# A change to a kernel

A Trainium2 kernel in raw Bass. Each change is traced through the code before it is run; then its result is given, and at the end why.

## The inputs

From the reference program:

~~~python
kernel_name = 'mk_conv_preact_d1_conv_nchw512_r2_c320a2'
_drawn_inputs = setup_inputs
def setup_inputs(seed: int=0):
    np.random.seed(seed)
    _w = jnp.asarray
    def _rec_inputs():
        import jax
        import jax.numpy as jnp
        _gk = jax.random.key(seed)
        x = -9.26e-05 + 0.9999 * jax.random.normal(jax.random.fold_in(_gk, 1), (32, 256, 48, 48), jnp.float32)
        return x
    x = _rec_inputs()
    def _L0_conv_setup():
        import jax, jax.numpy as jnp
        import numpy as np
        K = 3
        M = 4
        key = jax.random.key(seed)
        ks = jax.random.split(key, 10)
        N, C, H, W = (32, 256, 48, 48)
        Cm = C // M
        P = 256
        sc = 0.05
        x = jax.random.normal(ks[0], (N, C, H, W), jnp.float32)
        Wc = jax.random.normal(ks[1], (Cm, C), jnp.float32) * sc
        bc = jax.random.normal(ks[2], (Cm,), jnp.float32) * sc
        Wkk = jax.random.normal(ks[3], (K * K,), jnp.float32) * sc
        bkk = jax.random.normal(ks[4], (K * K,), jnp.float32) * sc
        Wck = jax.random.normal(ks[5], (Cm, 2), jnp.float32) * sc
        bck = jax.random.normal(ks[6], (Cm,), jnp.float32) * sc
        b_ad = jax.random.normal(ks[7], (Cm,), jnp.float32) * sc
        Wf = jax.random.normal(ks[8], (P, Cm), jnp.float32) * sc
        bf = jax.random.normal(ks[9], (P,), jnp.float32) * sc
        return {'x': x, 'Wc': Wc, 'bc': bc, 'Wkk': Wkk, 'bkk': bkk, 'Wck': Wck, 'bck': bck, 'b_ad': b_ad, 'Wf': Wf, 'bf': bf}
    _L0_conv_all = _L0_conv_setup()
    _L0_conv_in = {k: v for k, v in _L0_conv_all.items() if k in ('Wc', 'bc', 'Wkk', 'bkk', 'Wck', 'bck', 'b_ad', 'Wf', 'bf')}
    del _L0_conv_all
    return {'x': x, 'L0_conv_Wc': _L0_conv_in['Wc'], 'L0_conv_bc': _L0_conv_in['bc'], 'L0_conv_Wkk': _L0_conv_in['Wkk'], 'L0_conv_bkk': _L0_conv_in['bkk'], 'L0_conv_Wck': _L0_conv_in['Wck'], 'L0_conv_bck': _L0_conv_in['bck'], 'L0_conv_b_ad': _L0_conv_in['b_ad'], 'L0_conv_Wf': _L0_conv_in['Wf'], 'L0_conv_bf': _L0_conv_in['bf']}
def setup_inputs(seed=0):
    import zlib
    import numpy as np
    out = dict(_drawn_inputs(seed))
    spreads = {}
    factors = {'L0_conv_bc': 4.168,
     'L0_conv_Wkk': 64.0,
     'L0_conv_bkk': 8.0,
     'L0_conv_b_ad': 8.0,
     'L0_conv_bf': 4.329}
    for name, (base, spread) in spreads.items():
        noise = np.random.default_rng([zlib.crc32(name.encode()), seed]).standard_normal(out[name].shape)
        drawn = base * np.exp(spread * noise) if base else spread * noise
        out[name] = jnp.asarray(drawn.astype(out[name].dtype))
    for name, factor in factors.items():
        out[name] = (out[name] * factor).astype(out[name].dtype)
    return out
~~~

## The kernel

This version passes the check below. Parts that the changes do not touch are left out, as marked.

~~~python
from contextlib import ExitStack
import numpy as np
import concourse.bass as bass
import concourse.mybir as mybir
from concourse.alu_op_type import AluOpType as ALU
ACT = mybir.ActivationFunctionType
F32 = mybir.dt.float32
F16 = mybir.dt.float16
BF16 = mybir.dt.bfloat16
I32 = mybir.dt.int32
AX = mybir.AxisListType
P = 128
HALVES = 2
SIDE = 48
PIX = SIDE * SIDE
C = P * HALVES
CM = 64
K = 3
TAPS = K * K
TERMS = 3
BLOCK = SIDE // K
GROUP = 8
EPS = 1e-5
HROWS = SIDE // 2
HPIX = HROWS * SIDE
CHUNKS = 3
CROWS = HROWS // CHUNKS
CPIX = CROWS * SIDE
MAIN_ROWS = 10
MAIN = MAIN_ROWS * SIDE
REST_ROWS = HROWS - 2 * MAIN_ROWS
REST = REST_ROWS * SIDE
LEFT = 2
PITCH = LEFT + SIDE + 2
RING = 8
AHEAD = 5
FIRST, PAST = -3, 2
MEAN, NEG = TAPS, TAPS + 1
FEATS = TAPS + 2
XN_BOUND = 136.0
F16_SAFE = 30000.0
EXPONENT_BITS = 0x7F800000
BANK = 512
CONV_BANKS = (0, 1)
F_BANK = 2
STATS_BANK = 7
OUT_UNITS = ((0, 0, 5), (0, 1, 3), (0, 2, 5), (1, 0, 3), (1, 2, 5), (1, 1, 3))
AIDED = (1, 3)
DIRECT = (0, 2, 4, 5)
PIECES = ((0, MAIN, 0, MAIN), (MAIN, MAIN, HPIX, MAIN), (2 * MAIN, REST, 2 * MAIN, HPIX))
def count(images, add, per=1):
    return images * per + add
def wait(eng, sem, images, add=0, per=1):
    value = count(images, add, per)
    if not isinstance(value, int) or value > 0:
        eng.wait_ge(sem, value)
CONST_COLS = {
# ... lines 58 to 69 left out
def build(nc, x, consts, out):
    N = x.shape[0]
    assert N % 2 == 0 and N >= 2 * RING + AHEAD
    ctx = ExitStack()
    with ctx:
        def sb(name, shape, dt=F32):
            return ctx.enter_context(nc.sbuf_tensor(name, shape, dt))
        def sem(name):
            return ctx.enter_context(nc.semaphore(name))
        const = sb("const", [P, sum(CONST_COLS.values())])
        first = dict(zip(CONST_COLS, np.cumsum([0, *CONST_COLS.values()]).tolist()))
        def part(name):
            return const[:, first[name]:first[name] + CONST_COLS[name]]
        bcs, bads, bfs, bcr = (part(name) for name in ("bc", "b_ad", "bf", "bc_row"))
# ... lines 84 to 93 left out
        X = sb("X", [P, RING, HALVES, PIX])
        lone = sb("lone", [P, HALVES, 2 * MAIN])
        unused = sb("unused", [P, HALVES, PIX], BF16)
        feats = sb("feats", [P, 2, HALVES, FEATS])
# ... lines 98 to 107 left out
        dyn_hi = sb("dyn_hi", [P, 2, TAPS, CM], F16)
        dyn_lo = sb("dyn_lo", [P, 2, TAPS, CM], F16)
        f32 = sb("f32", [P, HROWS, SIDE])
        f_hi = sb("f_hi", [P, 2, HROWS + 2, PITCH], F16)
        f_lo = sb("f_lo", [P, 2, HROWS + 2, PITCH], F16)
        Y = sb("Y", [P, 2, HPIX])
        ps = ctx.enter_context(nc.psum_tensor("ps", [P, 8, BANK], F32))
        pst = ps[:, STATS_BANK, :]
        const_in = sem("const_in")
# ... lines 117 to 124 left out
        maxima = sem("maxima")
        gmean_mm = sem("gmean_mm")
        neg_ready = sem("neg_ready")
        squares = sem("squares")
        gvar_mm = sem("gvar_mm")
        var_ready = sem("var_ready")
# ... lines 131 to 135 left out
        relu_ready = sem("relu_ready")
# ... lines 137 to 139 left out
        dyn_hi_ready = sem("dyn_hi_ready")
        dyn_lo_ready = sem("dyn_lo_ready")
        f_mm = sem("f_mm")
        f_evac = sem("f_evac")
        flo_ready = sem("flo_ready")
        halo_hi = sem("halo_hi")
        halo_lo = sem("halo_lo")
        conv_begun = sem("conv_begun")
        main_mm = sem("main_mm")
        rest_mm = sem("rest_mm")
        y_main = sem("y_main")
        y_rest = sem("y_rest")
# ... lines 152 to 157 left out
        DYN_STEPS, NORM_STEPS, UNITS = 4, 3, len(OUT_UNITS)
        def over_images(eng, step):
            def at(i, u, lap):
                def im(k):
                    turns, slot = divmod(u + k, RING)
                    return i + k, slot, lap + turns
                return im
            for i in range(FIRST, RING):
                step(at(i, i % RING, i // RING))
            laps = (N - AHEAD) // RING
            with eng.Fori(1, laps) as lap:
                for u in range(RING):
                    step(at(lap * RING + u, u, lap))
            for i in range(RING * laps, N + PAST):
                step(at(i, i % RING, i // RING))
        def inside(i):
            return not isinstance(i, int) or 0 <= i < N
        def wait_loaded(eng, u, lap, t):
            eng.wait_ge(loaded[u][t], (lap + 1) * 16)
        def wait_left(eng, image, k):
            if k in AIDED:
                wait(eng, evacuated, image, AIDED.index(k) + 1, len(AIDED))
            else:
                wait(eng, result, image, DIRECT.index(k) + 1, len(DIRECT))
        def unit_out(u, k):
            t, piece, _ = OUT_UNITS[k]
            _, width, at, apart = PIECES[piece]
            if apart == width:
                return X[:, u, t, at:at + 2 * width].rearrange("p (b f) -> p b f", b=2)
            return X[:, u, t, :].rearrange("p (b f) -> p b f", b=2)[:, :, at:at + width]
        def unit_psum(k):
            _, piece, bank = OUT_UNITS[k]
            return ps[:, bank:bank + 2, 0:PIECES[piece][1]]
        def unit_lone(k):
            t, piece, _ = OUT_UNITS[k]
            return lone[:, t, :].rearrange("p (b f) -> p b f", b=2)
        block = ctx.enter_context(nc.Block())
        @block.sync
        def _(sp):
            sp.dma_start(const[:], consts).then_inc(const_in, 16)
            for b in range(RING):
                for t in range(HALVES):
                    sp.dma_start(X[:, b, t, :], xd[b, :, t, :]).then_inc(loaded[b][t], 16)
            def step(im):
                new, slot, turns = im(AHEAD)
                prev, pu, _ = im(-1)
                for t in range(HALVES):
                    if inside(new) and not (isinstance(new, int) and new < RING):
                        sp.wait_ge(stored[slot][t], turns * 16)
                        sp.dma_start(X[:, slot, t, :], xd[new, :, t, :]).then_inc(loaded[slot][t], 16)
                for t in range(HALVES):
                    if inside(prev):
                        sp.wait_ge(result, count(prev, 2 * (t + 1), len(DIRECT)))
                        sp.wait_ge(added, count(prev, 2 * (t + 1), len(DIRECT)))
                        sp.dma_start(od[prev, :, t, :], X[:, pu, t, :]).then_inc(stored[pu][t], 16)
            over_images(sp, step)
            for b in range(RING):
                for t in range(HALVES):
                    sp.wait_ge(stored[b][t], 16 * len(range(b, N, RING)))
        @block.gpsimd
        def _(pool):
            nc.gpsimd.memset(feats[:], 0.0).then_inc(pads_zero, 1)
            nc.gpsimd.memset(f_hi[:], 0.0).then_inc(pads_zero, 1)
            nc.gpsimd.memset(f_lo[:], 0.0).then_inc(pads_zero, 1)
            pool.wait_ge(weights_ready, 1)
            def step(im):
                def add_x(k, image):
                    n, u, lap = image
                    if inside(n):
                        pool.wait_ge(evacuated, count(n, AIDED.index(k) + 1, len(AIDED)))
                        nc.gpsimd.tensor_tensor(unit_out(u, k), unit_out(u, k), unit_lone(k), ALU.add) \
                            .then_inc(added, 2)
                def weight_sums(image):
                    n, u, lap = image
                    if not inside(n):
                        return
                    pool.wait_ge(gains_ready, count(n, 1))
                    wait(pool, dyn_lo_ready, n)
                    w0 = ck[:, 0:1, :].to_broadcast([P, TAPS, CM])
                    w1 = ck[:, 1:2, :].to_broadcast([P, TAPS, CM])
                    b0 = ck[:, 2:3, :].to_broadcast([P, TAPS, CM])
                    g = pool_g[:, u % 2, :].unsqueeze(2).to_broadcast([P, TAPS, CM])
                    s = mean_act[:, u % 2, 0:TAPS].unsqueeze(2).to_broadcast([P, TAPS, CM])
                    nc.gpsimd.tensor_tensor(dyn_a[:], w0, g, ALU.mult).then_inc(dyn_step, 1)
                    nc.gpsimd.tensor_tensor(dyn_b[:], w1, s, ALU.mult).then_inc(dyn_step, 1)
                    pool.wait_ge(dyn_step, count(n, 2, DYN_STEPS))
                    nc.gpsimd.tensor_tensor(dyn_a[:], dyn_a[:], dyn_b[:], ALU.add).then_inc(dyn_step, 1)
                    pool.wait_ge(dyn_step, count(n, 3, DYN_STEPS))
                    nc.gpsimd.tensor_tensor(dyn_a[:], dyn_a[:], b0, ALU.add).then_inc(dyn_step, 1)
                def f_low(image):
                    n, u, lap = image
                    if inside(n):
                        pool.wait_ge(f_evac, count(n, 2, 2))
                        inner = (slice(None), u % 2, slice(1, 1 + HROWS), slice(LEFT, LEFT + SIDE))
                        nc.gpsimd.tensor_tensor(f_lo[inner], f32[:], f_hi[inner], ALU.subtract) \
                            .then_inc(flo_ready, 1)
                add_x(3, im(-2))
                add_x(1, im(-1))
                f_low(im(1))
                weight_sums(im(2))
            over_images(pool, step)
        @block.scalar
        def _(act):
            act.wait_ge(pads_zero, 1)
            def step(im):
                cols = slice(LEFT, LEFT + SIDE)
                def unit(k, image):
                    n, u, lap = image
                    if inside(n):
                        t, _, _ = OUT_UNITS[k]
                        wait(act, added, n, 2 * AIDED.index(k) - 2, 2 * len(AIDED))
                        act.wait_ge(out_mm, count(n, k + 1, UNITS))
                        nc.scalar.activation(unit_lone(k), unit_psum(k), ACT.Identity,
                                             bias=out_bias[:, t:t + 1]).then_inc(evacuated, 1)
                def square_sum(t, image):
                    n, u, lap = image
                    if inside(n):
                        act.wait_ge(neg_ready, count(n, 1))
                        wait(act, squares, n, t - 1, HALVES)
                        nc.scalar.activation(unused[:, t], X[:, u, t, :], ACT.Square,
                                             bias=neg_mean[:, u % 2:u % 2 + 1],
                                             accum_out=sq[:, u % 2, t:t + 1]).then_inc(squares, 1)
                def channel_mean(t, image):
                    n, u, lap = image
                    if inside(n):
                        wait_loaded(act, u, lap, t)
                        wait(act, means, n, t - 1, HALVES)
                        wait(act, squares, n, t - 1, HALVES)
                        if t == 0:
                            wait(act, feats_read, n, -1)
                        nc.scalar.activation(unused[:, t], X[:, u, t, :], ACT.Identity, scale=1.0 / PIX,
                                             accum_out=feats[:, u % 2, t, MEAN:MEAN + 1]).then_inc(means, 1)
                def deviation(image):
                    n, u, lap = image
                    if inside(n):
                        act.wait_ge(var_ready, count(n, 1))
                        nc.scalar.activation(norm[:, u % 2, 1:2], norm[:, u % 2, 0:1], ACT.Sqrt) \
                            .then_inc(std_ready, 1)
                def f_out(image):
                    n, u, lap = image
                    if not inside(n):
                        return
                    act.wait_ge(fbias_ready, count(n, 1))
                    wait(act, rest_mm, n, -1)
                    if isinstance(n, int) and n == 0:
                        act.wait_ge(pads_zero, 3)
                    act.wait_ge(f_mm, count(n, CHUNKS, CHUNKS))
                    src = ps[:, F_BANK:F_BANK + CHUNKS, 0:CPIX].rearrange("p b (r w) -> p b r w", w=SIDE)
                    bias = f_bias[:, u % 2:u % 2 + 1]
                    rows = f_hi[:, u % 2, 1:1 + HROWS, LEFT:LEFT + SIDE]
                    nc.scalar.activation(rows.rearrange("p (b r) w -> p b r w", b=CHUNKS), src, ACT.Relu,
                                         bias=bias).then_inc(f_evac, 1)
                    wait(act, flo_ready, n)
                    nc.scalar.activation(f32[:].rearrange("p (b r) w -> p b r w", b=CHUNKS), src, ACT.Relu,
                                         bias=bias).then_inc(f_evac, 1)
                def halo(f, ready, per, sem_out, image):
                    n, u, lap = image
                    if inside(n):
                        act.wait_ge(ready, count(n, 1, per))
                        nc.scalar.activation(f[0:CM, u % 2, 1 + HROWS, cols], f[CM:P, u % 2, 1, cols],
                                             ACT.Identity).then_inc(sem_out, 1)
                        nc.scalar.activation(f[CM:P, u % 2, 0, cols], f[0:CM, u % 2, HROWS, cols],
                                             ACT.Identity).then_inc(sem_out, 1)
                def weights_high(image):
                    n, u, lap = image
                    if inside(n):
                        act.wait_ge(dyn_step, count(n, DYN_STEPS, DYN_STEPS))
                        wait(act, rest_mm, n, -1)
                        nc.scalar.activation(dyn_hi[:, u % 2], dyn_a[:], ACT.Relu).then_inc(dyn_hi_ready, 1)
                square_sum(0, im(2))
                square_sum(1, im(2))
                weights_high(im(1))
                unit(1, im(-1))
                channel_mean(0, im(3))
                deviation(im(2))
                channel_mean(1, im(3))
                f_out(im(1))
                halo(f_hi, f_evac, 2, halo_hi, im(1))
                unit(3, im(-1))
                halo(f_lo, flo_ready, 1, halo_lo, im(1))
            over_images(act, step)
        @block.vector
        def _(dve):
            done = [0]
            def link(ins):
                done[0] += 1
                ins.then_inc(setup_dve, 1)
                dve.wait_ge(setup_dve, done[0])
            def pow2_below(col):
                c = bnd[:, col:col + 1].bitcast(I32)
                link(nc.vector.tensor_scalar(c, c, EXPONENT_BITS, None, ALU.bitwise_and))
            dve.wait_ge(const_in, 16)
            link(nc.vector.scalar_tensor_tensor(out=wc_abs[:], in0=wct[:, :, 0:CM], scalar=-1.0, in1=wct[:, :, 0:CM],
                                                op0=ALU.mult, op1=ALU.max))
# ... lines 352 to 354 left out
            link(nc.vector.tensor_reduce(bnd[:, 8:11], ck[:], AX.X, ALU.max, apply_absolute_value=True))
            dve.wait_ge(bound_mm, 1)
            link(nc.vector.scalar_tensor_tensor(out=f_bound[:], in0=pst[:, 0:CM], scalar=XN_BOUND, in1=bc_abs[:],
                                                op0=ALU.mult, op1=ALU.add))
# ... lines 359 to 382 left out
            def step(im):
                def unit(k, image):
                    n, u, lap = image
                    if inside(n):
                        t, _, _ = OUT_UNITS[k]
                        dve.wait_ge(out_mm, count(n, k + 1, UNITS))
                        nc.vector.scalar_tensor_tensor(out=unit_out(u, k), in0=unit_psum(k),
                                                       scalar=out_bias[:, t:t + 1], in1=unit_out(u, k),
                                                       op0=ALU.add, op1=ALU.add).then_inc(result, 1)
                def gains(image):
                    n, u, lap = image
                    if inside(n):
                        dve.wait_ge(proj_mm, count(n, 1))
                        wait(dve, f_evac, n, -2, 2)
                        wait(dve, dyn_step, n, 2 - 2 * DYN_STEPS, DYN_STEPS)
                        nc.vector.tensor_scalar(f_bias[:, u % 2:u % 2 + 1], pst[:, 4 + NEG:5 + NEG], bcs[:], None,
                                                ALU.add).then_inc(fbias_ready, 1)
                        nc.vector.tensor_scalar(mean_act[:, u % 2], pst[:, 4:4 + TAPS + 1], bcs[:], 0.0,
                                                ALU.add, ALU.max).then_inc(relu_ready, 1)
                        dve.wait_ge(relu_ready, count(n, 1))
                        nc.vector.scalar_tensor_tensor(out=pool_g[:, u % 2, :], in0=kk[:, 0, :],
                                                       scalar=mean_act[:, u % 2, MEAN:MEAN + 1],
                                                       in1=kk[:, 1, :], op0=ALU.mult, op1=ALU.add) \
                            .then_inc(gains_ready, 1)
                def maximum(t, k, image):
                    n, u, lap = image
                    if inside(n):
                        if isinstance(n, int) and n == 0:
                            dve.wait_ge(pads_zero, 1)
                        wait_loaded(dve, u, lap, t)
                        rows = slice(BLOCK * SIDE * k, BLOCK * SIDE * (k + 1))
                        nc.vector.tensor_reduce(
                            feats[:, u % 2, t, K * k:K * (k + 1)],
                            X[:, u, t, rows].rearrange("p (h l w) -> p l h w", h=BLOCK, l=K),
                            AX.XY, ALU.max).then_inc(maxima, 1)
                def y_main_out(image):
                    n, u, lap = image
                    if inside(n):
                        dve.wait_ge(main_mm, count(n, 1))
                        nc.vector.tensor_copy(Y[:, u % 2, 0:2 * MAIN].rearrange("p (b f) -> p b f", b=2),
                                              ps[:, 0:2, 0:MAIN]).then_inc(y_main, 1)
                def y_rest_out(image):
                    n, u, lap = image
                    if inside(n):
                        dve.wait_ge(rest_mm, count(n, 1))
                        for q in range(2):
                            lanes = slice(CM * q, CM * (q + 1))
                            nc.vector.tensor_copy(Y[lanes, u % 2, 2 * MAIN:HPIX], ps[lanes, q, 0:REST]) \
                                .then_inc(y_rest, 1)
                def variance(image):
                    n, u, lap = image
                    if inside(n):
                        dve.wait_ge(gvar_mm, count(n, 1))
                        nc.vector.tensor_scalar(norm[:, u % 2, 0:1], pst[:, 2:3], pst[:, 3:4], EPS,
                                                ALU.add, ALU.add).then_inc(var_ready, 1)
                        dve.wait_ge(neg_ready, count(n, 1))
                        dve.wait_ge(maxima, count(n, HALVES * K, HALVES * K))
                        dve.wait_ge(means, count(n, HALVES, HALVES))
                        nc.vector.tensor_scalar(proj_in[:, u % 2], feats[:, u % 2], neg_mean[:, u % 2:u % 2 + 1],
                                                None, ALU.add).then_inc(feats_read, 1)
                def normalise(image):
                    n, u, lap = image
                    if inside(n):
                        dve.wait_ge(std_ready, count(n, 1))
                        var, std, r0, e, half = (norm[:, u % 2, q:q + 1] for q in range(5))
                        nc.vector.reciprocal(r0, std).then_inc(norm_step, 1)
                        dve.wait_ge(norm_step, count(n, 1, NORM_STEPS))
                        nc.vector.scalar_tensor_tensor(out=e, in0=r0, scalar=var, in1=r0,
                                                       op0=ALU.mult, op1=ALU.mult).then_inc(norm_step, 1)
                        dve.wait_ge(norm_step, count(n, 2, NORM_STEPS))
                        nc.vector.tensor_scalar(half, e, -0.5, 1.5, ALU.mult, ALU.add).then_inc(norm_step, 1)
                        dve.wait_ge(norm_step, count(n, 3, NORM_STEPS))
                        wait(dve, f_mm, n, -CHUNKS, CHUNKS)
                        nc.vector.tensor_scalar(wcn_t[:, u % 2], wct[:], r0, half, ALU.mult, ALU.mult) \
                            .then_inc(wcn_ready, 1)
                def negate_mean(image):
                    n, u, lap = image
                    if inside(n):
                        dve.wait_ge(gmean_mm, count(n, 1))
                        wait(dve, squares, n, -HALVES, HALVES)
                        nc.vector.tensor_scalar(neg_mean[:, u % 2:u % 2 + 1], pst[:, 0:1], pst[:, 1:2], -1.0,
                                                ALU.add, ALU.mult).then_inc(neg_ready, 1)
                def weights_low(image):
                    n, u, lap = image
                    if inside(n):
                        dve.wait_ge(dyn_hi_ready, count(n, 1))
                        nc.vector.scalar_tensor_tensor(out=dyn_lo[:, u % 2].rearrange("p k o -> p (k o)"),
                                                       in0=dyn_a[:].rearrange("p k o -> p (k o)"), scalar=0.0,
                                                       in1=dyn_hi[:, u % 2].rearrange("p k o -> p (k o)"),
                                                       op0=ALU.max, op1=ALU.subtract).then_inc(dyn_lo_ready, 1)
                unit(5, im(-2))
                maximum(0, 0, im(3))
                maximum(0, 1, im(3))
                unit(0, im(-1))
                maximum(0, 2, im(3))
                maximum(1, 0, im(3))
                maximum(1, 1, im(3))
                variance(im(2))
                y_main_out(im(0))
                weights_low(im(1))
                normalise(im(2))
                maximum(1, 2, im(3))
                unit(2, im(-1))
                gains(im(2))
                negate_mean(im(3))
                y_rest_out(im(0))
                unit(4, im(-1))
            over_images(dve, step)
        @block.tensor
        def _(pe):
            pe.wait_ge(const_in, 16)
            for t in range(HALVES):
                mm = nc.tensor.matmul(pst[:, CM + t:CM + t + 1], wft[0:CM, t, :], bads[0:CM, :],
                                      start=True, stop=True)
            mm.then_inc(bias_mm, 1)
            pe.wait_ge(setup_dve, 1)
            for t in range(HALVES):
                mm = nc.tensor.matmul(pst[:, 0:CM], ones[:], wc_abs[:, t, :],
                                      start=(t == 0), stop=(t == HALVES - 1))
            mm.then_inc(bound_mm, 1)
            pe.wait_ge(weights_ready, 1)
            def step(im):
                def conv(rows, term, image):
                    n, u, lap = image
                    if not inside(n):
                        return
                    if rows == MAIN_ROWS:
                        tiles = ((0, 0, 0), (1, 1, MAIN_ROWS), (0, 1, MAIN_ROWS), (1, 0, 0))
                    else:
                        tiles = ((0, 0, 2 * MAIN_ROWS), (1, 1, 2 * MAIN_ROWS))
                    if term == 0:
                        if rows == MAIN_ROWS:
                            pe.wait_ge(halo_hi, count(n, 2, 2))
                            pe.wait_ge(halo_lo, count(n, 2, 2))
                            pe.wait_ge(dyn_lo_ready, count(n, 1))
                            wait(pe, y_rest, n, 0, 2)
                        else:
                            pe.wait_ge(y_main, count(n, 1))
                        pe.sem_inc(conv_begun, 1)
                    w, f = ((dyn_hi, f_hi), (dyn_lo, f_hi), (dyn_hi, f_lo))[term]
                    for tap in range(TAPS):
                        dy, dx = divmod(tap, K)
                        for q, h, r in tiles:
                            lanes = slice(CM * q, CM * (q + 1))
                            mm = nc.tensor.matmul(
                                ps[CM * h:CM * (h + 1), CONV_BANKS[q], 0:rows * SIDE],
                                w[lanes, u % 2, tap, :],
                                f[lanes, u % 2, r + dy:r + dy + rows, LEFT - 1 + dx:LEFT - 1 + dx + SIDE],
                                start=(term == 0 and tap == 0), stop=(term == TERMS - 1 and tap == TAPS - 1))
                    if term == TERMS - 1:
                        mm.then_inc(main_mm if rows == MAIN_ROWS else rest_mm, 1)
                def project_f(image):
                    n, u, lap = image
                    if not inside(n):
                        return
                    pe.wait_ge(wcn_ready, count(n, 1))
                    wait(pe, f_evac, n, 0, 2)
                    for c in range(CHUNKS):
                        if c == 1 and inside(n - 2):
                            wait_left(pe, n - 2, 1)
                        for t in range(HALVES):
                            for h in range(2):
                                at = HPIX * h + CPIX * c
                                mm = nc.tensor.matmul(ps[CM * h:CM * (h + 1), F_BANK + c, 0:CPIX],
                                                      wcn_t[:, u % 2, t, 0:CM], X[:, u, t, at:at + CPIX],
                                                      start=(t == 0), stop=(t == HALVES - 1))
                        mm.then_inc(f_mm, 1)
                def unit(k, image):
                    n, u, lap = image
                    if not inside(n):
                        return
                    t, piece, bank = OUT_UNITS[k]
                    at, width, _, _ = PIECES[piece]
                    if k == 0:
                        pe.wait_ge(y_main, count(n, 1))
                        pe.wait_ge(y_rest, count(n, 2, 2))
                    if k == 1 and isinstance(n, int) and n == 0:
                        pe.wait_ge(f_evac, count(n + 1, 2, 2))
                    if k == 3 and inside(n + 2):
                        pe.wait_ge(f_evac, count(n + 2, 2, 2))
                    if k >= 2:
                        wait_left(pe, n, k - 2)
                    elif inside(n - 1):
                        wait_left(pe, n - 1, UNITS - 2 + k)
                    for q in range(2):
                        lanes = slice(CM * q, CM * (q + 1))
                        mm = nc.tensor.matmul(ps[:, bank + q, 0:width], wft[lanes, t, :],
                                              Y[lanes, u % 2, at:at + width],
                                              start=True, stop=True)
                    mm.then_inc(out_mm, 1)
                def group_mean(image):
                    n, u, lap = image
                    if inside(n):
                        pe.wait_ge(means, count(n, HALVES, HALVES))
                        wait(pe, relu_ready, n)
                        nc.tensor.matmul(pst[:, 0:HALVES], gavg[:], feats[:, u % 2, :, MEAN],
                                         start=True, stop=True).then_inc(gmean_mm, 1)
                def group_var(image):
                    n, u, lap = image
                    if inside(n):
                        pe.wait_ge(squares, count(n, HALVES, HALVES))
                        nc.tensor.matmul(pst[:, 2:2 + HALVES], gvar[:], sq[:, u % 2, :],
                                         start=True, stop=True).then_inc(gvar_mm, 1)
                def project(image):
                    n, u, lap = image
                    if inside(n):
                        pe.wait_ge(wcn_ready, count(n, 1))
                        for t in range(HALVES):
                            mm = nc.tensor.matmul(pst[:, 4:4 + FEATS], wcn_t[:, u % 2, t, :],
                                                  proj_in[:, u % 2, t, :],
                                                  start=(t == 0), stop=(t == HALVES - 1))
                        mm.then_inc(proj_mm, 1)
                conv(MAIN_ROWS, 0, im(0))
                unit(0, im(-1))
                conv(MAIN_ROWS, 1, im(0))
                unit(1, im(-1))
                conv(MAIN_ROWS, 2, im(0))
                group_var(im(2))
                project_f(im(1))
                conv(REST_ROWS, 0, im(0))
                unit(2, im(-1))
                project(im(2))
                conv(REST_ROWS, 1, im(0))
                unit(3, im(-1))
                group_mean(im(3))
                conv(REST_ROWS, 2, im(0))
                unit(4, im(-1))
                unit(5, im(-1))
            over_images(pe, step)
def kernel(x, L0_conv_Wc, L0_conv_bc, L0_conv_Wkk, L0_conv_bkk, L0_conv_Wck, L0_conv_bck,
           L0_conv_b_ad, L0_conv_Wf, L0_conv_bf):
    import concourse.bacc as bacc
    from concourse.bass_utils import run_bass_kernel_spmd
    x = np.asarray(x)
    n = x.shape[0]
    def twice(a, axis):
        return np.concatenate([np.asarray(a)] * 2, axis)
    def every(a):
        return np.broadcast_to(np.asarray(a).reshape(1, -1), (P, np.size(a)))
    groups = np.kron(np.eye(P * HALVES // GROUP), np.ones((GROUP // HALVES,) * 2))
    consts = {
        "wc_t": twice(np.asarray(L0_conv_Wc).T.reshape(P, HALVES, CM), 2),
        "wf_t": twice(np.asarray(L0_conv_Wf).reshape(P, HALVES, CM).transpose(2, 1, 0), 0),
        "bc": twice(L0_conv_bc, 0),
        "b_ad": twice(L0_conv_b_ad, 0),
        "bf": np.asarray(L0_conv_bf),
        "kk": np.concatenate([every(L0_conv_Wkk), every(L0_conv_bkk)], 1),
        "ck": np.concatenate([every(np.asarray(L0_conv_Wck).T), every(L0_conv_bck)], 1),
        "bc_row": every(L0_conv_bc),
        "group_avg": (groups / GROUP).astype(np.float32),
        "group_var": (groups / (GROUP * PIX)).astype(np.float32),
        "ones": np.ones((P, P), np.float32),
    }
    arrays = {
        "x": x.reshape(n, C, PIX),
        "consts": np.concatenate([consts[name].reshape(P, cols) for name, cols in CONST_COLS.items()], 1),
    }
    nc = bacc.Bacc("TRN2", target_bir_lowering=False, num_devices=1)
    args = [nc.dram_tensor(k, a.shape, mybir.dt.from_np(a.dtype), kind="ExternalInput").ap()
            for k, a in arrays.items()]
    out = nc.dram_tensor("out", (n, C, PIX), F32, kind="ExternalOutput").ap()
    build(nc, *args, out)
    r = run_bass_kernel_spmd(nc, [arrays], core_ids=[0])
    return r.results[0]["out"].reshape(x.shape)
~~~

## The check

Each version is built for the chip and then run in the instruction-level simulator with its race detector on. The run must end, and the outputs must be finite and agree with the reference within bounds. A version can fail by a data race, a semaphore race, a deadlock, NaN or inf, wrong values, a read of memory that it has not written, or a refusal by the build. The simulator fills memory that was never written with NaN and refuses most reads of bytes that still belong to an earlier tile.

## Change 1, to the kernel above

~~~diff
--- before.py
+++ after.py
@@ -30,11 +30,12 @@
 MAIN = MAIN_ROWS * SIDE
 REST_ROWS = HROWS - 2 * MAIN_ROWS
 REST = REST_ROWS * SIDE
+STACK_ROWS = 2 * (REST_ROWS + 1)
 LEFT = 2
 PITCH = LEFT + SIDE + 2
 RING = 8
 AHEAD = 5
-FIRST, PAST = -3, 2
+FIRST, PAST = -3, 1
 MEAN, NEG = TAPS, TAPS + 1
 FEATS = TAPS + 2
 XN_BOUND = 136.0
@@ -42,12 +43,13 @@
 EXPONENT_BITS = 0x7F800000
 BANK = 512
 CONV_BANKS = (0, 1)
+REST_BANK = 0
 F_BANK = 2
 STATS_BANK = 7
 OUT_UNITS = ((0, 0, 5), (0, 1, 3), (0, 2, 5), (1, 0, 3), (1, 2, 5), (1, 1, 3))
 AIDED = (1, 3)
 DIRECT = (0, 2, 4, 5)
-PIECES = ((0, MAIN, 0, MAIN), (MAIN, MAIN, HPIX, MAIN), (2 * MAIN, REST, 2 * MAIN, HPIX))
+PIECES = ((0, MAIN, 0), (MAIN, MAIN, PIX - 2 * MAIN), (2 * MAIN, REST, 2 * MAIN))
 def count(images, add, per=1):
     return images * per + add
 def wait(eng, sem, images, add=0, per=1):
@@ -110,6 +112,7 @@
         f32 = sb("f32", [P, HROWS, SIDE])
         f_hi = sb("f_hi", [P, 2, HROWS + 2, PITCH], F16)
         f_lo = sb("f_lo", [P, 2, HROWS + 2, PITCH], F16)
+        stack = sb("stack", [P, 2, STACK_ROWS, PITCH], F16)
         Y = sb("Y", [P, 2, HPIX])
         ps = ctx.enter_context(nc.psum_tensor("ps", [P, 8, BANK], F32))
         pst = ps[:, STATS_BANK, :]
@@ -142,8 +145,7 @@
         f_mm = sem("f_mm")
         f_evac = sem("f_evac")
         flo_ready = sem("flo_ready")
-        halo_hi = sem("halo_hi")
-        halo_lo = sem("halo_lo")
+        stacked = sem("stacked")
         conv_begun = sem("conv_begun")
         main_mm = sem("main_mm")
         rest_mm = sem("rest_mm")
@@ -181,10 +183,8 @@
                 wait(eng, result, image, DIRECT.index(k) + 1, len(DIRECT))
         def unit_out(u, k):
             t, piece, _ = OUT_UNITS[k]
-            _, width, at, apart = PIECES[piece]
-            if apart == width:
-                return X[:, u, t, at:at + 2 * width].rearrange("p (b f) -> p b f", b=2)
-            return X[:, u, t, :].rearrange("p (b f) -> p b f", b=2)[:, :, at:at + width]
+            _, width, at = PIECES[piece]
+            return X[:, u, t, at:at + 2 * width].rearrange("p (b f) -> p b f", b=2)
         def unit_psum(k):
             _, piece, bank = OUT_UNITS[k]
             return ps[:, bank:bank + 2, 0:PIECES[piece][1]]
@@ -251,8 +251,8 @@
                         inner = (slice(None), u % 2, slice(1, 1 + HROWS), slice(LEFT, LEFT + SIDE))
                         nc.gpsimd.tensor_tensor(f_lo[inner], f32[:], f_hi[inner], ALU.subtract) \
                             .then_inc(flo_ready, 1)
-                add_x(3, im(-2))
                 add_x(1, im(-1))
+                add_x(3, im(-1))
                 f_low(im(1))
                 weight_sums(im(2))
             over_images(pool, step)
@@ -260,7 +260,6 @@
         def _(act):
             act.wait_ge(pads_zero, 1)
             def step(im):
-                cols = slice(LEFT, LEFT + SIDE)
                 def unit(k, image):
                     n, u, lap = image
                     if inside(n):
@@ -310,31 +309,36 @@
                     wait(act, flo_ready, n)
                     nc.scalar.activation(f32[:].rearrange("p (b r) w -> p b r w", b=CHUNKS), src, ACT.Relu,
                                          bias=bias).then_inc(f_evac, 1)
-                def halo(f, ready, per, sem_out, image):
-                    n, u, lap = image
-                    if inside(n):
-                        act.wait_ge(ready, count(n, 1, per))
-                        nc.scalar.activation(f[0:CM, u % 2, 1 + HROWS, cols], f[CM:P, u % 2, 1, cols],
-                                             ACT.Identity).then_inc(sem_out, 1)
-                        nc.scalar.activation(f[CM:P, u % 2, 0, cols], f[0:CM, u % 2, HROWS, cols],
-                                             ACT.Identity).then_inc(sem_out, 1)
                 def weights_high(image):
                     n, u, lap = image
                     if inside(n):
                         act.wait_ge(dyn_step, count(n, DYN_STEPS, DYN_STEPS))
                         wait(act, rest_mm, n, -1)
                         nc.scalar.activation(dyn_hi[:, u % 2], dyn_a[:], ACT.Relu).then_inc(dyn_hi_ready, 1)
+                def stack_rows(f, part, image):
+                    n, u, lap = image
+                    if inside(n):
+                        if part == 0:
+                            act.wait_ge(f_evac, count(n, 1, 2))
+                        else:
+                            act.wait_ge(flo_ready, count(n, 1))
+                        lanes = slice(CM * part, CM * (part + 1))
+                        some = REST_ROWS + 1
+                        act.dma_start(stack[lanes, u % 2, 0:some, :], f[0:CM, u % 2, HROWS + 1 - some:HROWS + 1, :]) \
+                            .then_inc(stacked, 16)
+                        act.dma_start(stack[lanes, u % 2, some:STACK_ROWS, :], f[CM:P, u % 2, 1:1 + some, :]) \
+                            .then_inc(stacked, 16)
                 square_sum(0, im(2))
+                unit(1, im(-1))
                 square_sum(1, im(2))
+                unit(3, im(-1))
                 weights_high(im(1))
-                unit(1, im(-1))
                 channel_mean(0, im(3))
                 deviation(im(2))
                 channel_mean(1, im(3))
                 f_out(im(1))
-                halo(f_hi, f_evac, 2, halo_hi, im(1))
-                unit(3, im(-1))
-                halo(f_lo, flo_ready, 1, halo_lo, im(1))
+                stack_rows(f_hi, 0, im(1))
+                stack_rows(f_lo, 1, im(1))
             over_images(act, step)
         @block.vector
         def _(dve):
@@ -404,16 +408,15 @@
                                                        scalar=mean_act[:, u % 2, MEAN:MEAN + 1],
                                                        in1=kk[:, 1, :], op0=ALU.mult, op1=ALU.add) \
                             .then_inc(gains_ready, 1)
-                def maximum(t, k, image):
+                def maximum(t, image):
                     n, u, lap = image
                     if inside(n):
                         if isinstance(n, int) and n == 0:
                             dve.wait_ge(pads_zero, 1)
                         wait_loaded(dve, u, lap, t)
-                        rows = slice(BLOCK * SIDE * k, BLOCK * SIDE * (k + 1))
                         nc.vector.tensor_reduce(
-                            feats[:, u % 2, t, K * k:K * (k + 1)],
-                            X[:, u, t, rows].rearrange("p (h l w) -> p l h w", h=BLOCK, l=K),
+                            feats[:, u % 2, t, 0:K * K].rearrange("p (k l) -> p k l", k=K),
+                            X[:, u, t, :].rearrange("p (k h l w) -> p k l h w", k=K, h=BLOCK, l=K),
                             AX.XY, ALU.max).then_inc(maxima, 1)
                 def y_main_out(image):
                     n, u, lap = image
@@ -425,10 +428,8 @@
                     n, u, lap = image
                     if inside(n):
                         dve.wait_ge(rest_mm, count(n, 1))
-                        for q in range(2):
-                            lanes = slice(CM * q, CM * (q + 1))
-                            nc.vector.tensor_copy(Y[lanes, u % 2, 2 * MAIN:HPIX], ps[lanes, q, 0:REST]) \
-                                .then_inc(y_rest, 1)
+                        nc.vector.tensor_copy(Y[:, u % 2, 2 * MAIN:HPIX], ps[:, REST_BANK, 0:REST]) \
+                            .then_inc(y_rest, 1)
                 def variance(image):
                     n, u, lap = image
                     if inside(n):
@@ -436,7 +437,7 @@
                         nc.vector.tensor_scalar(norm[:, u % 2, 0:1], pst[:, 2:3], pst[:, 3:4], EPS,
                                                 ALU.add, ALU.add).then_inc(var_ready, 1)
                         dve.wait_ge(neg_ready, count(n, 1))
-                        dve.wait_ge(maxima, count(n, HALVES * K, HALVES * K))
+                        dve.wait_ge(maxima, count(n, HALVES, HALVES))
                         dve.wait_ge(means, count(n, HALVES, HALVES))
                         nc.vector.tensor_scalar(proj_in[:, u % 2], feats[:, u % 2], neg_mean[:, u % 2:u % 2 + 1],
                                                 None, ALU.add).then_inc(feats_read, 1)
@@ -470,23 +471,19 @@
                                                        in0=dyn_a[:].rearrange("p k o -> p (k o)"), scalar=0.0,
                                                        in1=dyn_hi[:, u % 2].rearrange("p k o -> p (k o)"),
                                                        op0=ALU.max, op1=ALU.subtract).then_inc(dyn_lo_ready, 1)
-                unit(5, im(-2))
-                maximum(0, 0, im(3))
-                maximum(0, 1, im(3))
+                maximum(0, im(3))
                 unit(0, im(-1))
-                maximum(0, 2, im(3))
-                maximum(1, 0, im(3))
-                maximum(1, 1, im(3))
+                unit(2, im(-1))
+                unit(4, im(-1))
+                y_main_out(im(0))
+                unit(5, im(-1))
                 variance(im(2))
-                y_main_out(im(0))
+                normalise(im(2))
                 weights_low(im(1))
-                normalise(im(2))
-                maximum(1, 2, im(3))
-                unit(2, im(-1))
+                maximum(1, im(3))
+                y_rest_out(im(0))
                 gains(im(2))
                 negate_mean(im(3))
-                y_rest_out(im(0))
-                unit(4, im(-1))
             over_images(dve, step)
         @block.tensor
         def _(pe):
@@ -502,35 +499,47 @@
             mm.then_inc(bound_mm, 1)
             pe.wait_ge(weights_ready, 1)
             def step(im):
-                def conv(rows, term, image):
+                def conv_main(term, image):
                     n, u, lap = image
                     if not inside(n):
                         return
-                    if rows == MAIN_ROWS:
-                        tiles = ((0, 0, 0), (1, 1, MAIN_ROWS), (0, 1, MAIN_ROWS), (1, 0, 0))
+                    if term == 0:
+                        pe.wait_ge(f_evac, count(n, 1, 2))
+                        pe.wait_ge(dyn_hi_ready, count(n, 1))
+                        wait(pe, y_rest, n)
                     else:
-                        tiles = ((0, 0, 2 * MAIN_ROWS), (1, 1, 2 * MAIN_ROWS))
-                    if term == 0:
-                        if rows == MAIN_ROWS:
-                            pe.wait_ge(halo_hi, count(n, 2, 2))
-                            pe.wait_ge(halo_lo, count(n, 2, 2))
-                            pe.wait_ge(dyn_lo_ready, count(n, 1))
-                            wait(pe, y_rest, n, 0, 2)
-                        else:
-                            pe.wait_ge(y_main, count(n, 1))
-                        pe.sem_inc(conv_begun, 1)
+                        pe.wait_ge(dyn_lo_ready if term == 1 else flo_ready, count(n, 1))
+                    pe.sem_inc(conv_begun, 1)
                     w, f = ((dyn_hi, f_hi), (dyn_lo, f_hi), (dyn_hi, f_lo))[term]
                     for tap in range(TAPS):
                         dy, dx = divmod(tap, K)
-                        for q, h, r in tiles:
+                        for q, h in ((0, 0), (1, 1), (0, 1), (1, 0)):
                             lanes = slice(CM * q, CM * (q + 1))
+                            r = REST_ROWS * q + MAIN_ROWS * h + dy
                             mm = nc.tensor.matmul(
-                                ps[CM * h:CM * (h + 1), CONV_BANKS[q], 0:rows * SIDE],
+                                ps[CM * h:CM * (h + 1), CONV_BANKS[q], 0:MAIN],
                                 w[lanes, u % 2, tap, :],
-                                f[lanes, u % 2, r + dy:r + dy + rows, LEFT - 1 + dx:LEFT - 1 + dx + SIDE],
+                                f[lanes, u % 2, r:r + MAIN_ROWS, LEFT - 1 + dx:LEFT - 1 + dx + SIDE],
                                 start=(term == 0 and tap == 0), stop=(term == TERMS - 1 and tap == TAPS - 1))
                     if term == TERMS - 1:
-                        mm.then_inc(main_mm if rows == MAIN_ROWS else rest_mm, 1)
+                        mm.then_inc(main_mm, 1)
+                def conv_rest(image):
+                    n, u, lap = image
+                    if not inside(n):
+                        return
+                    pe.wait_ge(y_main, count(n, 1))
+                    pe.wait_ge(stacked, count(n, 64, 64))
+                    for w, lanes in ((dyn_hi, slice(0, P)), (dyn_lo, slice(0, CM))):
+                        for tap in range(TAPS):
+                            dy, dx = divmod(tap, K)
+                            for h in range(2):
+                                r = REST_ROWS * h + dy
+                                mm = nc.tensor.matmul(
+                                    ps[CM * h:CM * (h + 1), REST_BANK, 0:REST],
+                                    w[lanes, u % 2, tap, :],
+                                    stack[lanes, u % 2, r:r + REST_ROWS, LEFT - 1 + dx:LEFT - 1 + dx + SIDE],
+                                    start=(w is dyn_hi and tap == 0), stop=(w is dyn_lo and tap == TAPS - 1))
+                    mm.then_inc(rest_mm, 1)
                 def project_f(image):
                     n, u, lap = image
                     if not inside(n):
@@ -539,7 +548,7 @@
                     wait(pe, f_evac, n, 0, 2)
                     for c in range(CHUNKS):
                         if c == 1 and inside(n - 2):
-                            wait_left(pe, n - 2, 1)
+                            wait_left(pe, n - 2, 5)
                         for t in range(HALVES):
                             for h in range(2):
                                 at = HPIX * h + CPIX * c
@@ -552,18 +561,19 @@
                     if not inside(n):
                         return
                     t, piece, bank = OUT_UNITS[k]
-                    at, width, _, _ = PIECES[piece]
+                    at, width, _ = PIECES[piece]
                     if k == 0:
                         pe.wait_ge(y_main, count(n, 1))
-                        pe.wait_ge(y_rest, count(n, 2, 2))
-                    if k == 1 and isinstance(n, int) and n == 0:
-                        pe.wait_ge(f_evac, count(n + 1, 2, 2))
-                    if k == 3 and inside(n + 2):
-                        pe.wait_ge(f_evac, count(n + 2, 2, 2))
+                        pe.wait_ge(y_rest, count(n, 1))
+                    if k == 1:
+                        if inside(n + 1):
+                            pe.wait_ge(f_evac, count(n + 1, 2, 2))
+                        elif inside(n - 1):
+                            wait_left(pe, n - 1, 5)
                     if k >= 2:
                         wait_left(pe, n, k - 2)
-                    elif inside(n - 1):
-                        wait_left(pe, n - 1, UNITS - 2 + k)
+                    elif k == 0 and inside(n - 1):
+                        wait_left(pe, n - 1, 4)
                     for q in range(2):
                         lanes = slice(CM * q, CM * (q + 1))
                         mm = nc.tensor.matmul(ps[:, bank + q, 0:width], wft[lanes, t, :],
@@ -592,22 +602,20 @@
                                                   proj_in[:, u % 2, t, :],
                                                   start=(t == 0), stop=(t == HALVES - 1))
                         mm.then_inc(proj_mm, 1)
-                conv(MAIN_ROWS, 0, im(0))
+                conv_main(0, im(0))
                 unit(0, im(-1))
-                conv(MAIN_ROWS, 1, im(0))
                 unit(1, im(-1))
-                conv(MAIN_ROWS, 2, im(0))
+                conv_main(1, im(0))
+                unit(2, im(-1))
+                unit(3, im(-1))
+                conv_main(2, im(0))
+                unit(4, im(-1))
+                unit(5, im(-1))
                 group_var(im(2))
                 project_f(im(1))
-                conv(REST_ROWS, 0, im(0))
-                unit(2, im(-1))
+                conv_rest(im(0))
                 project(im(2))
-                conv(REST_ROWS, 1, im(0))
-                unit(3, im(-1))
                 group_mean(im(3))
-                conv(REST_ROWS, 2, im(0))
-                unit(4, im(-1))
-                unit(5, im(-1))
             over_images(pe, step)
 def kernel(x, L0_conv_Wc, L0_conv_bc, L0_conv_Wkk, L0_conv_bkk, L0_conv_Wck, L0_conv_bck,
            L0_conv_b_ad, L0_conv_Wf, L0_conv_bf):
~~~

### Trace

1. The diff, in order.
- Constants: `STACK_ROWS` = 2*(4+1) = 10, `PAST` 2→1, `REST_BANK = 0`. `PIECES` loses `apart`, and piece 1 now starts at `PIX - 2 * MAIN` = 2304-960 = 1344.
- SBUF: new `stack` [128,2,10,52] F16.
- Semaphores: `halo_hi` and `halo_lo` become one `stacked`.
- `unit_out`: always one contiguous range of X.
- Pool: `add_x(3)` moves to im(-1), after `add_x(1)`.
- ACT: the halo copies go; `stack_rows` issues four DMAs per image, and the units move.
- DVE: `maximum` runs once per half, `y_rest_out` is one copy, and the order changes.
- PE: `conv` splits into `conv_main` and `conv_rest`; waits in `project_f` and `unit` change; new order.

2. Geometry of the main convolution. For q=0, `r = 10h + dy`, so the outputs are image rows 0..9 and 10..19, and the highest f row is 10+2+9 = 21. For q=1, `r = 4 + 10h + dy`, so bottom-half rows 4..13 and 14..23 give image rows 28..47. The highest f row is 25, the zeroed pad, and the lowest is 4. No halo row is read, so the removed copies leave no unmet read.

3. Geometry of the rest. `some` = 5. The top source is f rows 20..24 (image 19..23) and the bottom source is f rows 1..5 (image 24..28), so stack rows 0..9 hold image rows 19..28. For h=0 stack rows 0..5 give outputs 20..23; for h=1 stack rows 4..9 give outputs 24..27. Whole 52-column rows are copied, with pads zeroed by the memsets that `act.wait_ge(pads_zero, 3)` covers. Lanes 0..63 carry `f_hi` and 64..127 carry `f_lo`. `dyn_hi` over 128 lanes gives hi·hi + hi·lo, and `dyn_lo` over 64 lanes adds lo·hi, because `twice` duplicates the channels.

4. Do the output addresses agree? Piece 0 writes X 0..959, piece 2 writes 960..1343 and piece 1 writes 1344..2303. Y lane half h holds main rows 10h.. in cols 0..479, rows 28+10h.. in cols 480..959, and rows 20+4h.. in cols 960..1151. The unit's q follows that lane half. The values agree and tile X once.

5. PSUM accumulation. Main `start` at tap 0 covers four distinct bank × quadrant-pair regions. Rest `start` covers bank 0, lanes 0..63 and 64..127 separately. Interleaved units use banks 3 to 6. `conv_rest` waits for `y_main`, so bank 0 has been read; the next `conv_main` waits `y_rest >= n`. These close.

6. Banks 3,4 and 5,6.
- `project_f(n)` at c=1 waits `wait_left(n-2, 5)`: result >= 4(n-2)+4, the last direct unit.
- DVE order 0,2,4,5 matches `DIRECT`.
- Unit 1 of image n waits f_evac 2(n+1)+2. At n=31, `inside(32)` is false and it waits for unit 5 of image 30, result >= 124.
- Unit 0 waits for unit 4 of n-1, result 4(n-1)+3. Units 2..5 wait for k-2.
- `lone`: the pool's sequence is still add1(0), add3(0), add1(1), so added >= 4n-2 and >= 4n mean the same ops.

7. Could the new order deadlock? Take step i. PE's `conv_main(0..2)` need f_evac(i), dyn_hi(i), dyn_lo(i) and flo(i), all produced in step i-1. Unit 1 needs the second evacuation of i, also from step i-1. Unit 3 needs ACT's unit 1, which stands behind only `square_sum(0)`, whose `neg_ready` came at the end of DVE step i-1. DVE `y_main(i)` needs `conv_main(2)`; variance(i+2) needs `group_var`, after unit 5. ACT `deviation` follows, then `normalise`, while `project_f(i+1)` needs wcn(i+1) from step i-1. `conv_rest(i)` needs DMAs issued in ACT step i-1. `project(i+2)`, gains, `group_mean` and `negate_mean` close in order. No cycle. The first step i=-3 runs only im(3)=0 work; the last, i=32, runs im(-1)=31, so `PAST = 1` suffices.

8. The new reduction. `"p (k h l w) -> p k l h w"` has strides 768,16,48,1: partition plus four free dimensions, the same windows as before. Output is nine adjacent elements, and `maxima` now counts 2 per image, as variance waits. Whether the builder takes four free dimensions is plausible: the Trainium skill's SBUF page gives an operand a 4-D layout beside its channel count.

9. Space. `stack` adds 2*10*52*2 = 2080 bytes per partition. Some allocations are in left-out lines, so no total can be formed.

10. Reuse of Y, `stack`, `f_hi`, `f_lo`. Y for i is rewritten after DVE waited on all units of i-2. `f_out(m)` waits `rest_mm` >= m-1, so `conv_rest(m-2)` has finished reading `stack`. The source reads by the DMAs of m-2 are covered only through PE's stacked wait, so that wait's soundness matters.

11. Is `stacked` sound? Each image adds 4*16 = 64, and PE runs `pe.wait_ge(stacked, count(n, 64, 64))`, which is 64 for image 0. Image 0's DMAs are issued in ACT step -1. Image 1's follow in ACT step 0, after `f_out(1)`. That needs `rest_mm` count 1-1 = 0 (no wait), `f_mm` >= 6 and `fbias_ready`. PE issues `project_f(im(1))` before `conv_rest(im(0))`, so `f_mm` reaches 6 without PE having waited on `stacked`. ACT can therefore issue image 1's DMAs while image 0's are unfinished.

12. Does something else retire image 0's DMAs first? Only PE ever waits on `stacked`. Before image 1's DMAs, ACT's `flo_ready`, `out_mm`, `rest_mm` and `f_evac` waits say nothing of the completion of image 0's. For middle image m=12, `f_out(12)` waits `rest_mm` >= 11, covering images 0..10; image 11's four DMAs can be pending when image 12's start, and PE waits 768 for image 11. Increments from image 12 can fill that sum. The Trainium skill's DMA page says completion is not FIFO per issuing engine, that an HWDGE DMA's increments arrive per engine, and that two in-flight DMAs sharing a semaphore let a wait pass early. Sharing one ACT queue does not close this. `loaded` and `stored` avoid it with one semaphore per slot and half.

13. `conv_begun` now gets three increments per image; no printed line waits on it. The uses in left-out lines cannot be judged.

14. Weighing: geometry, banks, counts and liveness hold. The fault found is the `stacked` wait, which increments of two images' DMAs can meet; it recurs at every image with a successor. Likely timing leaves values right, since the earlier DMAs have most of a step to land, so the detector should name the wait first. A stale `stack` read follows from the same gap. The remaining doubt is whether the detector treats one queue's DMAs as ordered. The forecast is a semaphore race.

Verdict before the run: it fails with a semaphore race (chance of passing: 27 in 100).

### Result

The version failed with a semaphore race.

~~~text
SemaphoreRace: Activation (I-1046) increments semaphore 159:stacked from 64 to 80 and is not ordered after PE (I-3634)'s wait for it >= 64, which can be met by Activation (I-1016) (incremented it to 16), Activation (I-1017) (incremented it to 32), Activation (I-1019) (incremented it to 48), Activation (I-1020) (incremented it to 64) and also by Activation (I-1017) (incremented it to 32), Activation (I-1019) (incremented it to 48), Activation (I-1020) (incremented it to 64) and this update: on hardware the wait may pass after either.
~~~

## Trying a fix

Steps 11 and 12 found this fault: I-1016, I-1017, I-1019 and I-1020 are image 0's four DMAs, I-1046 is image 1's first, raising `stacked` from 64 to 80, and I-3634 is PE's wait in `conv_rest(0)`.

~~~diff
--- before.py
+++ after.py
@@ -321,4 +321,5 @@
                         if part == 0:
                             act.wait_ge(f_evac, count(n, 1, 2))
+                            wait(act, stacked, n, 0, 64)
                         else:
                             act.wait_ge(flo_ready, count(n, 1))
~~~

ACT now waits for 64 * n before image n's first copy, so each later increment is ordered after all those that PE's wait for image n-1 counts. Image 0 adds no wait. The awaited DMAs were issued one step earlier and wait on nothing further, so no cycle arises. Counts and space stay unchanged. The remaining risk is a value or data fault that the early stop hid; the recount of banks and buffers found none. Chance of passing: 85 in 100.

The patched version passed the check.

The run confirms the added ACT wait under this check; the patched version was not run on a chip. It cures the fault: image n's DMAs cannot be issued until image n-1's four have landed, so no later increment can fill the sum. It gives up the overlap of two images' stacking DMAs and can hold ACT there.

## Why change 1 failed

The Trainium skill's DMA page gives the rule: a DMA's increments arrive per engine, and of two DMAs in flight on one semaphore, the later one's increments can let a wait that counts only the earlier one pass early. Before the change no DMA was counted here: the halo rows were ACT activations, and that engine's queue is strict FIFO. A chip could therefore have read stale `stack` bytes; not run.

The trace in hindsight. The forecast of a semaphore race was right, and steps 11 and 12 decided it. The recounts hold: 768 for image 11, 124 at image 30, 2080 bytes for `stack`, three `conv_begun` increments per image.

The result settles step 14's doubt: the detector does not take the increments of these DMAs as ordered because one queue issued them. The patched version's pass shows that step 8's four free dimensions and step 9's unformed space total did not stop the build, and that no second fault that the check sees stood behind the first. Step 13 rested on left-out lines. Step 14's "Likely timing leaves values right" was a guess and stays not run. The stale `stack` read that it named goes with the early wait in the patched version.

To carry over. When a change counts the DMAs of successive images on one cumulative semaphore, check whether the next image's DMAs can be issued before the consumer has passed its wait or the earlier DMAs are known to have landed. If they can, their increments can replace a missing one, even from the same issuing engine.
